# A change to a kernel

A Trainium2 kernel in raw Bass. Each change is traced through the code before it is run; then its result is given, and at the end why.

## The inputs

From the reference program:

~~~python
kernel_name = 'mk_audio_tower_d1_tok_aud1d1024_r4_de934d'
~~~

The reference program's inputs, by name, type and shape:

~~~text
x: float32 [2, 327680]
L0_tok_W: float32 [256, 80]
L0_tok_b: float32 [256]
L0_tok_ln_gamma: float32 [256]
L0_tok_ln_beta: float32 [256]
L0_attn_Wq: float32 [256, 256]
L0_attn_bq: float32 [256]
L0_attn_Wv: float32 [256, 256]
L0_attn_bv: float32 [256]
L0_attn_hyperplanes: float32 [17, 6]
L0_ffn_base_w: float32 [256, 256]
L0_ffn_base_b: float32 [256]
L0_ffn_lora_A: float32 [8, 256, 16]
L0_ffn_lora_B: float32 [8, 16, 256]
L0_ffn_router_w: float32 [8, 256]
L0_ffn_router_b: float32 [8]
~~~

## The kernel

This version passes the check below. Parts that the changes do not touch are left out, as marked.

~~~python
import concourse.bass as bass
from concourse import mybir
from contextlib import ExitStack
FP32, BF16, FP16, INT32 = mybir.dt.float32, mybir.dt.bfloat16, mybir.dt.float16, mybir.dt.int32
ALU = mybir.AluOpType
ACT = mybir.ActivationFunctionType
AX = mybir.AxisListType
BATCH, SEQ, FRAME, HID = 2, 4096, 80, 256
HEADS, DH, BITS = 16, 16, 6
BUCKETS = 1 << BITS
EXPERTS, RANK = 8, 16
TOKENS = BATCH * SEQ
P = 128
GROUP = 512
SUB = GROUP // P
GROUPS = TOKENS // GROUP
FB = HID // P
TT = SEQ // P
HALF = 2048
CHUNK = 1024
MULT = 1536
EXPD = HALF - MULT
BANK = 512
# ... lines 24 to 26 left out
LN_EPS = 1e-5
LORA_SCALE = 2.0
QS = 4.0
SCORE = 1.0 / (QS * QS * HID ** 0.5)
# ... lines 31 to 34 left out
C_SLOTS, P_SLOTS, N_SLOTS = 3, 4, 2
class Steps:
    def __init__(self, eng, sem, base):
        self.eng, self.sem, self.base, self.n = eng, sem, base, 0
    def mark(self, ins):
        ins.then_inc(self.sem, 1)
        self.n += 1
        return self.n
    def wait(self, n):
        self.eng.wait_ge(self.sem, self.base + n)
def audio_tower(nc, x_t, w_tok, gamma, beta, wq_t, bq, wv_t, bv, hyper, hyper_b, base_w_t, base_b, lora_a, lora_b,
                router_t, router_b, eye, powers, head_ones, bucket_of, expert_rows, out, force_general=False):
    q_parts = nc.dram_tensor("q_parts", (2, HID, TOKENS), FP16).ap()
    v_rows = nc.dram_tensor("v_rows", (TOKENS, HID), FP32).ap()
    code_rows = nc.dram_tensor("code_rows", (HEADS, TOKENS), BF16).ap()
    norm_rows = nc.dram_tensor("norm_rows", (HEADS, TOKENS), FP32).ap()
    nu_rows = nc.dram_tensor("nu_rows", (HEADS, BATCH, SEQ), FP16).ap()
    with ExitStack() as ctx:
        def sb(name, shape, dt):
            return ctx.enter_context(nc.sbuf_tensor(name, shape, dt))
        def sem(name):
            return ctx.enter_context(nc.semaphore(name))
# ... lines 57 to 59 left out
        wq_sb = sb("wq_sb", [P, FB, HID], FP32)
        wv_sb = sb("wv_sb", [P, FB, HID], FP32)
        base_sb = sb("base_sb", [P, FB, HID], FP32)
        lora_a_sb = sb("lora_a_sb", [P, FB, EXPERTS * RANK], FP32)
        lora_b_sb = sb("lora_b_sb", [P, HID], FP32)
        router_sb = sb("router_sb", [P, FB, EXPERTS], FP32)
        bq_sb = sb("bq_sb", [P, FB], FP32)
        rows_sb = sb("rows_sb", [1, 2 * HID + EXPERTS + P], FP32)
        bv_row = rows_sb[0:1, 0:HID]
        base_b_row = rows_sb[0:1, HID:2 * HID]
        router_b_row = rows_sb[0:1, 2 * HID:2 * HID + EXPERTS]
        ones_row = rows_sb[0:1, 2 * HID + EXPERTS:]
        eye_sb = sb("eye_sb", [P, P], FP32)
        plane_sb = sb("plane_sb", [P, FB, HEADS * BITS], FP32)
        plane_b = sb("plane_b", [HEADS * BITS, 1], FP32)
        powers_sb = sb("powers_sb", [HEADS * BITS, HEADS], FP16)
        ones_h = sb("ones_h", [P, FB, HEADS], FP32)
        bucket_col = sb("bucket_col", [P, 1], FP32)
        expert_sb = sb("expert_sb", [EXPERTS, P], FP32)
        wait_carrier = sb("wait_carrier", [1, 1], FP32)
        neg_half = sb("neg_half", [P, SUB], FP32)
        hidden = sb("hidden", [P, TOKENS // P, HID], FP32)
# ... lines 82 to 97 left out
        def scratch(at, n, shape=None):
            v = flat[:, at:at + n]
            return v.rearrange("p (a b) -> p a b", b=shape) if shape else v
        def narrow(at, n, rows, dt):
            return coeff[0:rows, :, :].rearrange("p a b -> p (a b)")[:, at:at + n].bitcast(dt)
        x_in = narrow(0, 2 * GROUP, FRAME + 1, FP32)
        y = scratch(0, 1024, HID)
        x1 = scratch(2048, 1024, HID)
        x1t = scratch(3072, 1024, GROUP)
        q32 = scratch(4096, 1024, GROUP)
        sq = scratch(5120, 1024, GROUP)
        v_sb = scratch(6144, 1024, HID)
        q16 = [scratch(7168, 512).bitcast(FP16).rearrange("p (a b) -> p a b", b=GROUP),
               scratch(7680, 512).bitcast(FP16).rearrange("p (a b) -> p a b", b=GROUP)]
        norm_sb = narrow(1024, 2 * GROUP, HEADS, FP32)
        bits = narrow(2048, GROUP, HEADS * BITS, FP16)
        code_sb = narrow(2560, GROUP, HEADS, BF16)
        stats = sb("stats", [P, SUB, 6], FP32)
# ... lines 116 to 122 stand in the diff
        logit = sb("logit", [P, SUB, EXPERTS], FP32)
        ranked = sb("ranked", [P, SUB, 8], FP32)
        e_w = sb("e_w", [P, SUB, EXPERTS], FP32)
        e_mask = sb("e_mask", [P, SUB, EXPERTS], FP32)
        e_sum = sb("e_sum", [P, SUB], FP32)
        e_inv = sb("e_inv", [P, SUB], FP32)
        w_t = narrow(3072, 2 * GROUP, EXPERTS, FP32)
        norms = flat[0:ALL_HEADS, 0:SEQ]
        mids = flat[0:ALL_HEADS, SEQ:2 * SEQ]
        nu16 = narrow(0, SEQ, ALL_HEADS, FP16)
        peak = sb("peak", [32, 32], FP32)
        peak_t = sb("peak_t", [32, 32], FP32)
        peak_all = sb("peak_all", [1, 1], FP32)
        flag = sb("flag", [1, 1], INT32)
        row_max4 = sb("row_max4", [P, 4], FP32)
        row_max = sb("row_max", [P, TT], FP32)
        nu_t = sb("nu_t", [TT, P], FP32)
        nu_t16 = sb("nu_t16", [TT, P], FP16)
        psum = ctx.enter_context(nc.psum_tensor("psum", [P, 8 * BANK], FP32))
        def banks(a, n, shape=None, rows=P):
            v = psum[0:rows, a * BANK:(a + n) * BANK]
            return v.rearrange("p (a b) -> p a b", b=shape) if shape else v
        hp, xtp, qp, vp = banks(0, 2, HID), banks(2, 2, GROUP), banks(4, 2, GROUP), banks(6, 2, HID)
        planes_p, norm_p = banks(0, 1, rows=HEADS * BITS), banks(1, 1, rows=HEADS)
        code_row_p, code_col_p = banks(2, 1, rows=HEADS), banks(3, 1)[:, 0:SUB * HEADS]
        x_slot = [banks(0, 2), banks(2, 2)]
        x_pair, x_single = banks(0, 2), [banks(2, 1), banks(3, 1)]
        x_far, x_near = banks(4, 1), banks(5, 1)
        acc = [banks(6, 1), banks(7, 1)]
        x2tp, logit_p, w_tp = banks(0, 2, GROUP), banks(2, 1)[:, 0:SUB * EXPERTS], banks(3, 1, rows=EXPERTS)
        axt_p, w_exp_p, out_p = banks(4, 1), banks(5, 1), banks(6, 2, HID)
        weights_in = sem("weights_in")
        planes_in = sem("planes_in")
        consts_set = sem("consts_set")
# ... lines 157 to 162 stand in the diff
        gained = sem("gained")
        affine_ready = sem("affine_ready")
        gelu_ready = sem("gelu_ready")
        x1_ready = sem("x1_ready")
        x1t_psum = sem("x1t_psum")
        x1t_ready = sem("x1t_ready")
        q_psum = sem("q_psum")
        v_psum = sem("v_psum")
        q32_ready = sem("q32_ready")
        sq_ready = sem("sq_ready")
        v_ready = sem("v_ready")
        q16_ready = sem("q16_ready")
        planes_psum = sem("planes_psum")
        norm_psum = sem("norm_psum")
        bits_ready = sem("bits_ready")
        codes_psum = sem("codes_psum")
        norm_ready = sem("norm_ready")
        codes_ready = sem("codes_ready")
        q_stored = sem("q_stored")
        v_stored = sem("v_stored")
        code_stored = sem("code_stored")
        norm_stored = sem("norm_stored")
# ... lines 185 to 217 left out
        f_x2 = sem("f_x2")
        f_x2t_psum = sem("f_x2t_psum")
        f_x2t = sem("f_x2t")
# ... lines 221 to 225 left out
        f_wt = sem("f_wt")
        f_wexp_psum = sem("f_wexp_psum")
        f_wexp = sem("f_wexp")
        f_wax = sem("f_wax")
        f_out_psum = sem("f_out_psum")
        f_out = sem("f_out")
        stored = sem("stored")
        WEIGHT_LOADS = 18
        HEAD_LOADS = 15
        PIECE = 512
        PIECES = SEQ // PIECE + 4
        block = ctx.enter_context(nc.Block())
        def lag(eng, s, value):
            if not (isinstance(value, int) and value <= 0):
                eng.wait_ge(s, value)
        def over_groups(eng, body):
# ... lines 242 to 247 stand in the diff
            for dst, src in (
                (wtok_sb[:, :], w_tok),
                (gamma_sb[:, :], gamma.rearrange("(a n) -> a n", a=1).broadcast_to((P, HID))),
                (beta_sb[:, :], beta.rearrange("(a n) -> a n", a=1).broadcast_to((P, HID))),
                (wq_sb[:, :, :], wq_t.rearrange("(c p) n -> p c n", p=P)),
                (wv_sb[:, :, :], wv_t.rearrange("(c p) n -> p c n", p=P)),
                (base_sb[:, :, :], base_w_t.rearrange("(c p) n -> p c n", p=P)),
                (lora_a_sb[:, :, :], lora_a.rearrange("(c p) n -> p c n", p=P)),
                (lora_b_sb[:, :], lora_b),
                (router_sb[:, :, :], router_t.rearrange("(c p) n -> p c n", p=P)),
                (bq_sb[:, :], bq),
                (bv_row, bv.rearrange("(a n) -> a n", a=1)),
                (base_b_row, base_b.rearrange("(a n) -> a n", a=1)),
                (router_b_row, router_b.rearrange("(a n) -> a n", a=1)),
                (eye_sb[:, :], eye),
                (powers_sb[:, :], powers),
                (ones_h[:, :, :], head_ones),
                (bucket_col[:, :], bucket_of),
                (expert_sb[:, :], expert_rows),
            ):
                sp.dma_start(dst, src).then_inc(weights_in, 16)
                n += 1
            assert n == WEIGHT_LOADS
            sp.wait_ge(consts_set, 1)
            for h in range(HEADS):
                f, r = divmod(h * DH, P)
# ... lines 274 to 294 stand in the diff
            sp.wait_ge(code_stored, 16 * GROUPS)
            for b in range(BATCH):
                sp.dma_start(norms[b * HEADS:(b + 1) * HEADS, :], norm_rows[:, b * SEQ:(b + 1) * SEQ]).then_inc(norms_in, 16)
            def operand_rows(k_dst, q_dst, h16, off, s):
                for i in range(4):
                    for dst, part in ((k_dst, i // 2), (q_dst, i % 2)):
                        sp.dma_start(dst[DH * i:DH * (i + 1), :],
                                     q_parts[part, bass.ds(h16, DH), bass.ds(off, SEQ)]).then_inc(s, 16)
            sp.wait_ge(flag_ready, 1)
            wide = sp.value_load(flag[0:1, 0:1], min_val=0, max_val=1)
            with sp.If(wide < 1):
                sp.wait_ge(nu_ready, 1)
                for b in range(BATCH):
                    sp.dma_start(nu_rows[:, b, :], nu16[b * HEADS:(b + 1) * HEADS, :]).then_inc(nu_stored, 16)
                sp.wait_ge(nu_stored, 16 * BATCH)
            with sp.Else():
                with sp.Fori(0, BATCH) as b:
                    with sp.Fori(0, HEADS) as local:
# ... lines 313 to 316 left out
                        sp.dma_start(nu_rows[bass.ds(local, 1), bass.ds(b, 1), :].rearrange("a b (i p) -> (a b i) p", p=P), nu_t16[:, :]).then_inc(nu_stored, 16)
                sp.wait_ge(nu_stored, 16 * ALL_HEADS)
            def load_head(b, local, odd, first=False):
# ... lines 320 to 324 left out
                for i in range(4):
                    sp.dma_start(q_near[odd][DH * i:DH * (i + 1), :, :],
                                 q_parts[i % 2, bass.ds(local * DH, DH), bass.ds(b * SEQ, SEQ)].rearrange("d (a s) -> d a s", a=2)[:, :, MULT:HALF]).then_inc(s, 16)
                sp.dma_start(codes[odd][:, :], code_rows[bass.ds(local, 1), bass.ds(b * SEQ, SEQ)].broadcast_to((P, SEQ))).then_inc(s, 16)
                sp.dma_start(v_op[odd][:, :, 0:DH],
                             v_rows[bass.ds(b * SEQ, SEQ), bass.ds(local * DH, DH)].rearrange("(i p) d -> p i d", p=P)).then_inc(s, 16)
                lag(sp, shift_rows, h * PIECES)
                sp.dma_start(nu_b[P // 2:P, :], nu_rows[bass.ds(local, 1), bass.ds(b, 1), :].rearrange("a b s -> (a b) s").broadcast_to((P // 2, SEQ))).then_inc(s, 16)
            load_head(0, 0, 0, first=True)
            load_head(0, 1, 1, first=True)
            with sp.Fori(1, HEADS // 2) as pair:
                for odd in range(2):
                    load_head(0, pair * 2 + odd, odd)
            with sp.Fori(0, HEADS // 2) as pair:
                for odd in range(2):
                    load_head(1, pair * 2 + odd, odd)
            def out_group(g):
                sp.wait_ge(f_out, g + 1)
                sp.dma_start(out[bass.ds(g * GROUP, GROUP), :].rearrange("(k p) c -> p k c", p=P), out_sb).then_inc(stored, 16)
            with sp.Fori(0, GROUPS) as g:
                out_group(g)
            sp.wait_ge(stored, 16 * GROUPS)
        @block.gpsimd
        def _(pool):
# ... lines 349 to 351 left out
            pool.memset(ones_row, 1.0).then_inc(consts_set, 1)
# ... lines 353 to 357 left out
            def group(g):
                inv_sqrt(g * 2 + 1)
                pool.wait_ge(y_ready, g + 1)
                pool.tensor_tensor(y, y, gamma_sb[:, :].unsqueeze(1).broadcast_to((P, SUB, HID)), ALU.mult).then_inc(gained, 1)
                pool.wait_ge(gained, g + 1)
                pool.tensor_tensor(y, y, beta_sb[:, :].unsqueeze(1).broadcast_to((P, SUB, HID)), ALU.add).then_inc(affine_ready, 1)
                inv_sqrt(g * 2 + 2)
            over_groups(pool, group)
            up = slice(P // 2, P)
            def piece(h, odd, i):
                if i < SEQ // PIECE:
                    to = q_op[odd][up, i * PIECE:(i + 1) * PIECE]
                    pool.tensor_tensor(to, to, nu_b[up, i * PIECE:(i + 1) * PIECE], ALU.mult).then_inc(shift_rows, 1)
# ... lines 371 to 381 left out
            with pool.Fori(0, BATCH) as b:
                with pool.Fori(0, HEADS // 2) as p:
                    pair = b * (HEADS // 2) + p
                    for n in range(STEPS):
                        pool.wait_ge(masked_exp, pair * (2 * STEPS) + (2 * n + 4))
                        to = work[:, n % P_SLOTS, MULT:HALF]
                        pool.tensor_tensor(to, to, near_p[:, n % N_SLOTS, :], ALU.add).then_inc(mixed, 1)
                        if 20 <= n < 20 + PIECES:
                            pool.wait_ge(mixed, pair * STEPS + (n + N_SLOTS + 1))
                            if n == 20:
                                pool.wait_ge(onehots, pair * 2 + 2)
                            piece(pair * 2 + 1, 1, n - 20)
                        if HEAD_STEPS + 20 <= n < HEAD_STEPS + 20 + PIECES:
                            with pool.If(pair < ALL_HEADS // 2 - 1):
                                pool.wait_ge(mixed, pair * STEPS + (n + N_SLOTS + 1))
                                if n == HEAD_STEPS + 20:
                                    pool.wait_ge(onehots, pair * 2 + 3)
                                piece(pair * 2 + 2, 0, n - HEAD_STEPS - 20)
            with pool.Fori(0, GROUPS) as g:
                inv_sqrt(g + 2 * GROUPS + 1)
# ... lines 402 to 410 stand in the diff
                for f in range(FB):
# ... lines 412 to 421 stand in the diff
                act.wait_ge(probs_used, rounds * TT + P_SLOTS + TT)
                act.wait_ge(acc_turned, rounds + 1)
                act.activation(att_sb[:, half, :], acc[half], ACT.Copy).then_inc(acc_copied, 1)
            with act.Fori(0, ALL_HEADS // 2) as pair:
                for n in range(STEPS):
                    act.wait_ge(probs_used, pair * STEPS + (n + 1))
                    act.wait_ge(mixed, pair * STEPS + (n + 1))
                    act.wait_ge(masked_ready, pair * STEPS + (n + 1))
                    act.activation(work[:, n % P_SLOTS, MULT:HALF], x_far, ACT.Exp, scale=FAR * SCORE).then_inc(masked_exp, 1)
                    act.activation(near_p[:, n % N_SLOTS, :], x_near, ACT.Exp, scale=NEAR * SCORE).then_inc(masked_exp, 1)
                    act.wait_ge(scaled, pair * (2 * STEPS) + (2 * n + 5))
                    act.activation(work[:, n % P_SLOTS, 0:MULT], work[:, n % P_SLOTS, 0:MULT], ACT.Exp, scale=SCORE).then_inc(probs_ready, 1)
# ... lines 434 to 459 stand in the diff
                    for f in range(FB):
                        mm = pe.transpose(xtp[:, f, k * P:(k + 1) * P], x1[:, k, f * P:(f + 1) * P], eye_sb[:, :])
                mm.then_inc(x1t_psum, 1)
                pe.wait_ge(x1t_ready, g + 1)
                lag(pe, q32_ready, g * FB)
                for f in range(FB):
                    for c in range(FB):
                        mm = pe.matmul(qp[:, f, :], wq_sb[:, c, f * P:(f + 1) * P], x1t[:, c, :], start=(c == 0), stop=(c == FB - 1))
                mm.then_inc(q_psum, 1)
                lag(pe, v_ready, g)
                for k in range(SUB):
                    for c in range(FB):
                        pe.matmul(vp[:, k, :], x1t[:, c, k * P:(k + 1) * P], wv_sb[:, c, :], start=(c == 0), stop=False)
# ... lines 473 to 479 stand in the diff
                pe.wait_ge(sq_ready, g + 1)
                for f in range(FB):
                    mm = pe.matmul(norm_p, ones_h[:, f, :], sq[:, f, :], start=(f == 0), stop=(f == FB - 1))
                mm.then_inc(norm_psum, 1)
                pe.wait_ge(bits_ready, g + 1)
                pe.matmul(code_row_p, powers_sb[:, :], bits[:, :], start=True, stop=True)
# ... lines 486 to 492 stand in the diff
                pe.wait_ge(gen_zero, 2)
                with pe.Fori(0, ALL_HEADS) as h:
                    with pe.Fori(0, TT) as i:
                        pe.wait_ge(gen_in, h * (8 * 16) + 8 * 16)
                        for c in range(4):
                            n = (h * TT + i) * 4 + c
                            pe.wait_ge(gen_maxed, n + 1)
                            for j in range(2):
                                mm = pe.matmul(x_slot[c % 2][:, j * BANK:(j + 1) * BANK], q_op[0][:, bass.ds(i * P, P)],
                                               k_op[0][:, c * CHUNK + j * BANK:c * CHUNK + (j + 1) * BANK], start=True, stop=True)
                            mm.then_inc(gen_scores, 1)
                    pe.wait_ge(gen_rows, h * TT + TT)
                    pe.transpose(psum[0:TT, 4 * BANK:4 * BANK + P], row_max[:, :], eye_sb[:, :]).then_inc(gen_turned, 1)
            def scores(pair, n):
                odd, half, t = n // HEAD_STEPS, n // TT % 2, n % TT
                keys = k_op[odd][:, t * P:(t + 1) * P]
                pe.wait_ge(scaled, pair * (2 * STEPS) + (2 * n + 2))
                for j in range(2):
                    q0 = half * HALF + j * BANK
                    mm = pe.matmul(x_pair[:, j * BANK:(j + 1) * BANK], keys, q_op[odd][:, q0:q0 + BANK], start=True, stop=True)
                mm.then_inc(pair_ready, 1)
# ... lines 514 to 521 left out
            def values(pair, n):
# ... lines 523 to 527 left out
                for j in range(4):
                    mm = pe.matmul(acc[half][32 * j:32 * (j + 1), :], v_op[odd][:, t, :], work[:, n % P_SLOTS, j * BANK:(j + 1) * BANK],
                                   start=(t == 0), stop=(t == TT - 1), tile_position=(0, 32 * j))
                mm.then_inc(probs_used, 1)
            def turn(rounds, half):
                pe.wait_ge(acc_copied, rounds + 1)
                for i in range(4):
                    mm = pe.transpose(acc[half][:, i * P:(i + 1) * P], att_sb[:, half, i * P:(i + 1) * P], eye_sb[:, :])
                mm.then_inc(acc_turned, 1)
# ... lines 537 to 540 left out
            with pe.Fori(0, ALL_HEADS // 2) as pair:
                for n in range(STEPS):
                    if n + 2 == HEAD_STEPS:
                        pe.wait_ge(shift_rows, pair * (2 * PIECES) + 2 * PIECES)
                    if n + 2 < STEPS:
                        scores(pair, n + 2)
                        values(pair, n)
                        masked_scores(pair, n + 2)
                    else:
                        if n + 2 == STEPS:
                            with pe.If(pair < ALL_HEADS // 2 - 1):
                                pe.wait_ge(shift_rows, pair * (2 * PIECES) + 3 * PIECES)
                                scores(pair + 1, 0)
                        values(pair, n)
                        with pe.If(pair < ALL_HEADS // 2 - 1):
                            if n + 1 == STEPS:
                                scores(pair + 1, 1)
                            masked_scores(pair + 1, n + 2 - STEPS)
# ... lines 559 to 565 stand in the diff
                        mm = pe.transpose(x2tp[:, f, k * P:(k + 1) * P], x2[:, k, f * P:(f + 1) * P], eye_sb[:, :])
# ... lines 567 to 594 stand in the diff
                apart(s)
                for k in range(SUB):
                    at = s.mark(dve.bn_stats(stats[:, k, :], src(k)))
                s.wait(at)
                apart(s)
                for k in range(SUB):
                    at = s.mark(dve.bn_aggr(mv[:, k, :], stats[:, k, :]))
                s.wait(at)
                dve.tensor_scalar(var_e[:, :], mv[:, :, 1], eps, None, ALU.add).then_inc(var_ready, 1)
            def normalise(s, dst, src, done):
                for k in range(SUB):
                    ins = dve.tensor_scalar(dst(k), src(k), mv[:, k, 0:1], rstd[:, k:k + 1], ALU.subtract, ALU.mult)
                    if k < SUB - 1:
                        s.mark(ins)
                ins.then_inc(done, 1)
            for i in range(2):
                dve.memset(v_op[i][:, :, :], 0.0).then_inc(vec, 1)
            dve.memset(peak[:, :], 0.0).then_inc(vec, 1)
            dve.wait_ge(vec, 3)
            for i in range(2):
                dve.memset(v_op[i][:, :, DH:DH + 1], 1.0).then_inc(vec, 1)
            dve.wait_ge(vec, 5)
# ... lines 617 to 636 stand in the diff
                lag(dve, norm_stored, g * 16)
# ... lines 638 to 648 stand in the diff
            dve.wait_ge(peak_ready, 1)
            s.wait(s.mark(dve.transpose(peak_t[:, :], peak[:, :])))
            s.wait(s.mark(dve.tensor_reduce(peak_all[:, :], peak_t[0:1, :], AX.X, ALU.max)))
            s.wait(s.mark(dve.tensor_scalar(peak_all[:, :], peak_all[:, :], -1.0 if force_general else SAFE, None, ALU.is_le)))
            dve.tensor_scalar(flag[:, :], peak_all[:, :], -1.0, 1.0, ALU.mult, ALU.add).then_inc(flag_ready, 1)
            dve.wait_ge(mids_ready, 1)
            s.wait(s.mark(dve.tensor_tensor(mids, mids, norms, ALU.add)))
            s.wait(s.mark(dve.tensor_scalar(mids, mids, 0.5 / NEAR, None, ALU.mult)))
            s.wait(s.mark(dve.tensor_single_scalar(mids.bitcast(INT32), mids.bitcast(INT32), KEEP_5_BITS, ALU.bitwise_and)))
            dve.tensor_copy(nu16, mids).then_inc(nu_ready, 1)
            dve.wait_ge(nu_ready, 1)
            VEC2 = VEC1 + s.n
            wide = dve.value_load(flag[0:1, 0:1], min_val=0, max_val=1)
            with dve.If(wide > 0):
                dve.memset(x_slot[0], 0.0).then_inc(gen_maxed, 1)
                dve.memset(x_slot[1], 0.0).then_inc(gen_maxed, 1)
# ... lines 665 to 667 left out
                with dve.Fori(0, ALL_HEADS) as h:
                    with dve.Fori(0, TT) as i:
# ... lines 670 to 674 left out
                        dve.tensor_reduce(row_max[:, bass.ds(i, 1)], row_max4[:, :], AX.X, ALU.max).then_inc(gen_rows, 1)
                        dve.wait_ge(gen_rows, h * TT + i + 1)
                    dve.wait_ge(gen_turned, h + 1)
                    g2 = Steps(dve, gen_vec, h * 2)
                    g2.wait(g2.mark(dve.tensor_scalar(nu_t[:, :], psum[0:TT, 4 * BANK:4 * BANK + P], 1.0625 / FAR, None, ALU.mult)))
                    g2.wait(g2.mark(dve.tensor_single_scalar(nu_t[:, :].bitcast(INT32), nu_t[:, :].bitcast(INT32), KEEP_5_BITS, ALU.bitwise_and)))
# ... lines 681 to 697 left out
            def onehot(nth, odd, b, local):
# ... lines 699 to 702 left out
                dve.tensor_scalar(q_near[odd][up, :, :], last, bucket_col[up, 0:1], -BIG, ALU.not_equal, ALU.mult).then_inc(key_hots, 1)
                dve.tensor_scalar(far_add[up, :, :], last, bucket_col[up, 0:1], -BIG, ALU.is_equal, ALU.mult).then_inc(key_hots, 1)
                dve.tensor_scalar(q_op[odd][up, :], codes[odd][up, :], bucket_col[up, 0:1], NEAR, ALU.is_equal, ALU.subtract).then_inc(onehots, 1)
                dve.tensor_copy(code_col[odd][:, :], code_cols[:, bass.ds(b * TT, TT), bass.ds(local, 1)].rearrange("p i a -> p (i a)")).then_inc(code_col_ready, 1)
# ... lines 707 to 712 left out
            def attended(rounds, half, b, local):
                turned = acc[half].rearrange("p (i j d) -> p j i d", j=4, d=32)
                inv = inv_den[:, :].rearrange("p (j i) -> p j i", j=4)
                dve.wait_ge(acc_turned, rounds + 3)
                dve.reciprocal(inv, turned[:, :, :, DH]).then_inc(att_steps, 1)
                dve.wait_ge(att_steps, rounds * 2 + 3)
                dve.tensor_tensor(att_tok[:, :, :].rearrange("p (j i) d -> p j i d", j=4), turned[:, :, :, 0:DH],
                                  inv.unsqueeze(3).broadcast_to((P, 4, 4, DH)), ALU.mult).then_inc(acc_free, 1)
                dve.wait_ge(acc_free, rounds + 3)
                rows = hidden[:, bass.ds(b * TT + half * 16, 16), bass.ds(local * DH, DH)]
                dve.tensor_tensor(rows, rows, att_tok[:, :, :], ALU.add).then_inc(att_steps, 1)
            onehot(0, 0, 0, 0)
            def scale(pair, n, tile, q0, width):
                dve.tensor_tensor(work[:, n % P_SLOTS, q0:q0 + width], tile, coeff[:, n % C_SLOTS, q0:q0 + width], ALU.mult).then_inc(scaled, 1)
# ... lines 727 to 743 left out
                        with dve.Else():
                            with dve.If(b > 0):
                                attended(pair * 4 - 1, 1, 0, HEADS - 1)
                    if n == 12:
                        onehot(pair, 1, b, p * 2 + 1)
                    if n == HEAD_STEPS + 12:
                        with dve.If(p < HEADS // 2 - 1):
                            onehot(pair + 1, 0, b, (p * 2 + 2) & (HEADS - 1))
                        with dve.Else():
                            with dve.If(b < 1):
                                onehot(pair + 1, 0, 1, 0)
                    if n % TT == 6 and n > TT:
                        r = n // TT - 1
                        attended(pair * 4 + r, r % 2, b, p * 2 + r // 2)
            with dve.Fori(0, BATCH) as b:
# ... lines 759 to 770 stand in the diff
                for k in range(SUB):
                    at = s.mark(dve.max(ranked[:, k, :], logit[:, k, :]))
                s.wait(at)
                dve.tensor_tensor(e_w[:, :, :], logit[:, :, :], ranked[:, :, 0:1].broadcast_to((P, SUB, EXPERTS)), ALU.subtract).then_inc(f_diff, 1)
                at = s.mark(dve.tensor_tensor(e_mask[:, :, :], logit[:, :, :], ranked[:, :, 1:2].broadcast_to((P, SUB, EXPERTS)), ALU.is_ge))
                dve.wait_ge(f_exp, g + 1)
                s.wait(at)
                s.wait(s.mark(dve.tensor_tensor(e_mask[:, :, :], e_w[:, :, :], e_mask[:, :, :], ALU.mult)))
# ... lines 779 to 791 stand in the diff
    from concourse import mybir as _mybir
    from concourse.bass_utils import run_bass_kernel_spmd as _run
    x = inputs["x"]
    lay = _np.ascontiguousarray
    head_ones = _np.zeros((P, FB, HEADS), _np.float32)
    for h in range(HEADS):
        f, r = divmod(h * DH, P)
        head_ones[r:r + DH, f, h] = 1.0
    powers = _np.kron(_np.eye(HEADS), 2.0 ** _np.arange(BITS)[:, None]).astype(_np.float16)
    arrays = {
        "x_t": lay(_np.reshape(x, (TOKENS, FRAME)).T),
        "w_tok": lay(_np.concatenate([_np.asarray(inputs["L0_tok_W"]).T, _np.asarray(inputs["L0_tok_b"])[None]])),
        "gamma": inputs["L0_tok_ln_gamma"],
        "beta": inputs["L0_tok_ln_beta"],
        "wq_t": lay(_np.asarray(inputs["L0_attn_Wq"]).T),
        "bq": _np.reshape(inputs["L0_attn_bq"], (FB, P)).T,
# ... lines 808 to 813 left out
        "lora_a": lay(_np.reshape(_np.transpose(inputs["L0_ffn_lora_A"], (1, 0, 2)), (HID, EXPERTS * RANK))),
        "lora_b": lay(_np.reshape(inputs["L0_ffn_lora_B"], (EXPERTS * RANK, HID))),
# ... lines 816 to 821 left out
        "expert_rows": _np.kron(_np.eye(EXPERTS), _np.ones((1, RANK))).astype(_np.float32),
# ... lines 823 to 830 left out
~~~

## The check

Each version is built for the chip and then run in the instruction-level simulator with its race detector on. The run must end, and the outputs must be finite and agree with the reference within bounds. A version can fail by a data race, a semaphore race, a deadlock, NaN or inf, wrong values, a read of memory that it has not written, or a refusal by the build. The simulator fills memory that was never written with NaN and refuses most reads of bytes that still belong to an earlier tile.

## Change 1, to the kernel above

~~~diff
--- before.py
+++ after.py
@@ -116,7 +116,7 @@
         mv = sb("mv", [P, SUB, 2], FP32)
         var_e = sb("var_e", [P, SUB], FP32)
         rstd = sb("rstd", [P, SUB], FP32)
-        x2, x2t = y, scratch(1024, 1024, GROUP)
+        x2, x2t = y, [scratch(1024, 1024, GROUP), scratch(4096, 1024, GROUP)]
         wax = scratch(2048, 512)
         w_exp = scratch(2560, 512)
         out_sb = scratch(3072, 1024, HID)
@@ -157,6 +157,8 @@
         x_loaded = sem("x_loaded")
         tok_ready = sem("tok_ready")
         vec = sem("vec")
+        vec_b = sem("vec_b")
+        route = sem("route")
         var_ready = sem("var_ready")
         rstd_ready = sem("rstd_ready")
         y_ready = sem("y_ready")
@@ -242,6 +244,20 @@
             body(0)
             with eng.Fori(1, GROUPS) as g:
                 body(g)
+        def two_stages(eng, ahead, both, behind):
+            ahead(0)
+            both(0)
+            with eng.Fori(1, GROUPS - 1) as g:
+                both(g)
+            behind(GROUPS - 1)
+        def after_groups(eng, body):
+            body(0, 0, 2)
+            body(1, 1, 2)
+            with eng.Fori(1, GROUPS // 2 - 1) as two:
+                body(two * 2, 0, 2)
+                body(two * 2 + 1, 1, 2)
+            body(GROUPS - 2, 0, 1)
+            body(GROUPS - 1, 1, 0)
         @block.sync
         def _(sp):
             n = 0
@@ -274,21 +290,26 @@
                 sp.dma_start(plane_sb[r:r + DH, f, h * BITS:(h + 1) * BITS], hyper[0:DH, :]).then_inc(planes_in, 16)
                 sp.dma_start(plane_b[h * BITS:(h + 1) * BITS, :], hyper_b).then_inc(planes_in, 16)
             sp.wait_ge(consts_set, 3)
-            def group(g):
+            def load_group(g):
                 lag(sp, tok_ready, g)
                 sp.dma_start(x_in[0:FRAME, :], x_t[:, bass.ds(g * GROUP, GROUP)]).then_inc(x_loaded, 16)
-                def leave(g):
-                    sp.wait_ge(v_ready, g + 1)
-                    sp.wait_ge(q16_ready, g + 1)
-                    sp.wait_ge(norm_ready, g + 1)
-                    sp.dma_start(v_rows[bass.ds(g * GROUP, GROUP), :].rearrange("(k p) c -> p k c", p=P), v_sb).then_inc(v_stored, 16)
-                    for part in range(2):
-                        sp.dma_start(q_parts[part, :, bass.ds(g * GROUP, GROUP)].rearrange("(f p) s -> p f s", p=P), q16[part]).then_inc(q_stored, 16)
-                    sp.dma_start(norm_rows[:, bass.ds(g * GROUP, GROUP)], norm_sb[:, :]).then_inc(norm_stored, 16)
-                    sp.wait_ge(codes_ready, g + 1)
-                    sp.dma_start(code_rows[:, bass.ds(g * GROUP, GROUP)], code_sb[:, :]).then_inc(code_stored, 16)
+            def leave(g):
+                sp.wait_ge(v_ready, g + 1)
+                sp.wait_ge(q16_ready, g + 1)
+                sp.wait_ge(norm_ready, g + 1)
+                sp.wait_ge(codes_ready, g + 1)
+                sp.dma_start(v_rows[bass.ds(g * GROUP, GROUP), :].rearrange("(k p) c -> p k c", p=P), v_sb).then_inc(v_stored, 16)
+                for part in range(2):
+                    sp.dma_start(q_parts[part, :, bass.ds(g * GROUP, GROUP)].rearrange("(f p) s -> p f s", p=P), q16[part]).then_inc(q_stored, 16)
+                sp.dma_start(norm_rows[:, bass.ds(g * GROUP, GROUP)], norm_sb[:, :]).then_inc(norm_stored, 16)
+                sp.dma_start(code_rows[:, bass.ds(g * GROUP, GROUP)], code_sb[:, :]).then_inc(code_stored, 16)
+            load_group(0)
+            load_group(1)
+            with sp.Fori(0, GROUPS - 2) as g:
+                load_group(g + 2)
                 leave(g)
-            over_groups(sp, group)
+            leave(GROUPS - 2)
+            leave(GROUPS - 1)
             sp.wait_ge(norm_stored, 16 * GROUPS)
             sp.wait_ge(v_stored, 16 * GROUPS)
             sp.wait_ge(q_stored, 32 * GROUPS)
@@ -402,9 +423,10 @@
         @block.scalar
         def _(act):
             act.wait_ge(weights_in, 16 * WEIGHT_LOADS)
-            def group(g):
+            def gelu(g):
                 act.wait_ge(affine_ready, g + 1)
                 act.activation(hidden[:, bass.ds(g * SUB, SUB), :], y, ACT.Gelu).then_inc(gelu_ready, 1)
+            def queries(g):
                 act.wait_ge(x1t_psum, g + 1)
                 act.activation(x1t, xtp, ACT.Copy).then_inc(x1t_ready, 1)
                 act.wait_ge(q_psum, g + 1)
@@ -412,10 +434,18 @@
                     act.activation(q32[:, f, :], qp[:, f, :], ACT.Identity, bias=bq_sb[:, f:f + 1]).then_inc(q32_ready, 1)
                 act.wait_ge(q32_ready, g * FB + FB)
                 act.activation(sq, q32, ACT.Square, scale=QS).then_inc(sq_ready, 1)
+            def group_values(g):
                 act.wait_ge(v_psum, g + 1)
                 lag(act, v_stored, g * 16)
                 act.activation(v_sb, vp, ACT.Copy).then_inc(v_ready, 1)
-            over_groups(act, group)
+            def both(g):
+                queries(g)
+                gelu(g + 1)
+                group_values(g)
+            def behind(g):
+                queries(g)
+                group_values(g)
+            two_stages(act, gelu, both, behind)
             act.wait_ge(peak_ready, 1)
             act.activation(mids, norms, ACT.Sqrt, scale=peak[:, 0:1]).then_inc(mids_ready, 1)
             def copy_acc(rounds, half):
@@ -434,26 +464,40 @@
                     if n % TT == 3 and n > TT:
                         copy_acc(pair * 4 + (n // TT - 1), (n // TT - 1) % 2)
                 copy_acc(pair * 4 + 3, 1)
-            with act.Fori(0, GROUPS) as g:
+            def turned(g, par):
                 act.wait_ge(f_x2t_psum, g + 1)
-                act.activation(x2t, x2tp, ACT.Copy).then_inc(f_x2t, 1)
+                act.activation(x2t[par], x2tp, ACT.Copy).then_inc(f_x2t, 1)
+            def route_exp(g):
                 act.wait_ge(f_diff, g + 1)
                 act.activation(e_w[:, :, :], e_w[:, :, :], ACT.Exp).then_inc(f_exp, 1)
+            def weights_turned(g):
                 act.wait_ge(f_wt_psum, g + 1)
                 act.activation(w_t[:, :], w_tp, ACT.Copy).then_inc(f_wt, 1)
+            def weights_wide(g):
                 act.wait_ge(f_wexp_psum, g + 1)
                 act.activation(w_exp, w_exp_p, ACT.Copy).then_inc(f_wexp, 1)
+            def after(g, par, more):
+                weights_turned(g)
+                if more:
+                    turned(g + 1, 1 - par)
+                    route_exp(g + 1)
+                weights_wide(g)
+            turned(0, 0)
+            route_exp(0)
+            after_groups(act, after)
         @block.tensor
         def _(pe):
             pe.wait_ge(weights_in, 16 * WEIGHT_LOADS)
             pe.wait_ge(consts_set, 4)
             pe.wait_ge(planes_in, 32 * HEADS)
-            def group(g):
+            def tokens(g):
                 pe.wait_ge(x_loaded, g * 16 + 16)
-                lag(pe, norm_ready, g)
+                lag(pe, y_ready, g)
+                lag(pe, norm_ready, g - 1)
                 for k in range(SUB):
                     mm = pe.matmul(hp[:, k, :], x_in[:, k * P:(k + 1) * P], wtok_sb[:, :], start=True, stop=True)
                 mm.then_inc(tok_ready, 1)
+            def project(g, ahead):
                 pe.wait_ge(x1_ready, g + 1)
                 lag(pe, codes_ready, g)
                 for k in range(SUB):
@@ -473,7 +517,7 @@
                     mm = pe.matmul(vp[:, k, :], ones_row, bv_row, start=False, stop=True)
                 mm.then_inc(v_psum, 1)
                 pe.wait_ge(q32_ready, g * FB + FB)
-                pe.wait_ge(y_ready, g + 1)
+                pe.wait_ge(y_ready, g + 1 + ahead)
                 for f in range(FB):
                     mm = pe.matmul(planes_p, plane_sb[:, f, :], q32[:, f, :], start=(f == 0), stop=(f == FB - 1))
                 mm.then_inc(planes_psum, 1)
@@ -486,7 +530,10 @@
                 for k in range(SUB):
                     mm = pe.matmul(code_col_p[:, k * HEADS:(k + 1) * HEADS], bits[:, k * P:(k + 1) * P], powers_sb[:, :], start=True, stop=True)
                 mm.then_inc(codes_psum, 1)
-            over_groups(pe, group)
+            def both(g):
+                tokens(g + 1)
+                project(g, 1)
+            two_stages(pe, tokens, both, lambda g: project(g, 0))
             pe.wait_ge(flag_ready, 1)
             wide = pe.value_load(flag[0:1, 0:1], min_val=0, max_val=1)
             with pe.If(wide > 0):
@@ -559,7 +606,7 @@
                     if n % TT == 4 and n > TT:
                         turn(pair * 4 + (n // TT - 1), (n // TT - 1) % 2)
                 turn(pair * 4 + 3, 1)
-            with pe.Fori(0, GROUPS) as g:
+            def route_scores(g, par):
                 pe.wait_ge(f_x2, g + 1)
                 for k in range(SUB):
                     for f in range(FB):
@@ -567,28 +614,37 @@
                 mm.then_inc(f_x2t_psum, 1)
                 pe.wait_ge(f_x2t, g + 1)
                 for k in range(SUB):
+                    to = logit_p[:, k * EXPERTS:(k + 1) * EXPERTS]
                     for c in range(FB):
-                        pe.matmul(logit_p[:, k * EXPERTS:(k + 1) * EXPERTS], x2t[:, c, k * P:(k + 1) * P], router_sb[:, c, :], start=(c == 0), stop=False)
-                    mm = pe.matmul(logit_p[:, k * EXPERTS:(k + 1) * EXPERTS], ones_row, router_b_row, start=False, stop=True)
+                        pe.matmul(to, x2t[par][:, c, k * P:(k + 1) * P], router_sb[:, c, :], start=(c == 0), stop=False)
+                    mm = pe.matmul(to, ones_row, router_b_row, start=False, stop=True)
                 mm.then_inc(f_logits, 1)
-                for c in range(FB):
-                    pe.matmul(axt_p, lora_a_sb[:, c, :], x2t[:, c, :], start=(c == 0), stop=(c == FB - 1))
+            def after(g, par, more):
                 pe.wait_ge(f_w, g + 1)
                 for k in range(SUB):
                     mm = pe.transpose(w_tp[:, k * P:(k + 1) * P], e_w[:, k, :], eye_sb[:, :])
                 mm.then_inc(f_wt_psum, 1)
+                if more:
+                    route_scores(g + 1, 1 - par)
+                for c in range(FB):
+                    pe.matmul(axt_p, lora_a_sb[:, c, :], x2t[par][:, c, :], start=(c == 0), stop=(c == FB - 1))
                 pe.wait_ge(f_wt, g + 1)
                 pe.matmul(w_exp_p, expert_sb[:, :], w_t[:, :], start=True, stop=True).then_inc(f_wexp_psum, 1)
-                pe.wait_ge(f_wax, g + 1)
+                lag(pe, f_out, g)
                 for k in range(SUB):
                     for c in range(FB):
-                        pe.matmul(out_p[:, k, :], x2t[:, c, k * P:(k + 1) * P], base_sb[:, c, :], start=(c == 0), stop=False)
+                        pe.matmul(out_p[:, k, :], x2t[par][:, c, k * P:(k + 1) * P], base_sb[:, c, :], start=(c == 0), stop=False)
                     pe.matmul(out_p[:, k, :], ones_row, base_b_row, start=False, stop=False)
+                    if k == 0:
+                        pe.wait_ge(f_wax, g + 1)
                     mm = pe.matmul(out_p[:, k, :], wax[:, k * P:(k + 1) * P], lora_b_sb[:, :], start=False, stop=True)
                 mm.then_inc(f_out_psum, 1)
+            route_scores(0, 0)
+            after_groups(pe, after)
         @block.vector
         def _(dve):
-            PRO, EPI = 28, 23
+            LN_STEPS = 2 + 2 * SUB + SUB - 1
+            ROUTE_STEPS = SUB + 6
             def apart(s):
                 s.mark(dve.memset(wait_carrier[:, :], 0.0))
             def norm_stats(s, src, eps):
@@ -617,20 +673,29 @@
             dve.wait_ge(planes_in, 32 * HEADS)
             dve.wait_ge(weights_in, 16 * WEIGHT_LOADS)
             VEC0 = 5
-            def group(g):
-                s = Steps(dve, vec, g * PRO + VEC0)
+            def hidden_rows(g):
+                return lambda k: hidden[:, bass.ds(g * SUB + k, 1), :].rearrange("p a c -> p (a c)")
+            def tokens(g):
+                s = Steps(dve, vec, g * (2 * LN_STEPS) + VEC0)
                 dve.wait_ge(tok_ready, g + 1)
                 norm_stats(s, lambda k: hp[:, k, :], LN_EPS)
                 dve.wait_ge(rstd_ready, g * 2 + 1)
                 normalise(s, lambda k: y[:, k, :], lambda k: hp[:, k, :], y_ready)
+                assert s.n == LN_STEPS
+            def attention_input(g):
+                s = Steps(dve, vec, g * (2 * LN_STEPS) + (VEC0 + LN_STEPS))
                 dve.wait_ge(gelu_ready, g + 1)
-                norm_stats(s, lambda k: hidden[:, bass.ds(g * SUB + k, 1), :].rearrange("p a c -> p (a c)"), LN_EPS)
+                norm_stats(s, hidden_rows(g), LN_EPS)
                 dve.wait_ge(rstd_ready, g * 2 + 2)
-                normalise(s, lambda k: x1[:, k, :], lambda k: hidden[:, bass.ds(g * SUB + k, 1), :].rearrange("p a c -> p (a c)"), x1_ready)
+                normalise(s, lambda k: x1[:, k, :], hidden_rows(g), x1_ready)
+                assert s.n == LN_STEPS
+            def split_queries(g):
                 dve.wait_ge(q32_ready, g * FB + FB)
                 lag(dve, q_stored, g * 32)
-                s.wait(s.mark(dve.tensor_scalar(q16[0], q32, QS, None, ALU.mult)))
+                dve.tensor_scalar(q16[0], q32, QS, None, ALU.mult).then_inc(vec_b, 1)
+                dve.wait_ge(vec_b, g * 2 + 1)
                 dve.scalar_tensor_tensor(q16[1], q32, QS, q16[0], ALU.mult, ALU.subtract).then_inc(q16_ready, 1)
+            def buckets(g):
                 dve.wait_ge(planes_psum, g + 1)
                 dve.tensor_scalar(bits[:, :], planes_p, plane_b[:, 0:1], 0.0, ALU.add, ALU.is_ge).then_inc(bits_ready, 1)
                 dve.wait_ge(norm_psum, g + 1)
@@ -638,11 +703,21 @@
                 dve.tensor_copy(norm_sb[:, :], norm_p).then_inc(norm_ready, 1)
                 dve.wait_ge(codes_psum, g + 1)
                 lag(dve, code_stored, g * 16)
-                s.mark(dve.tensor_copy(code_sb[:, :], code_row_p))
+                dve.tensor_copy(code_sb[:, :], code_row_p).then_inc(vec_b, 1)
                 dve.tensor_copy(code_cols[:, bass.ds(g * SUB, SUB), :], code_col_p.rearrange("p (k h) -> p k h", h=HEADS)).then_inc(codes_ready, 1)
-                assert s.n == PRO
-            over_groups(dve, group)
-            VEC1 = VEC0 + PRO * GROUPS
+            def ahead(g):
+                tokens(g)
+                attention_input(g)
+            def both(g):
+                tokens(g + 1)
+                split_queries(g)
+                attention_input(g + 1)
+                buckets(g)
+            def behind(g):
+                split_queries(g)
+                buckets(g)
+            two_stages(dve, ahead, both, behind)
+            VEC1 = VEC0 + 2 * LN_STEPS * GROUPS
             s = Steps(dve, vec, VEC1)
             dve.wait_ge(norms_in, 16 * BATCH)
             dve.tensor_reduce(peak[:, 0:1], norms, AX.X, ALU.max).then_inc(peak_ready, 1)
@@ -759,12 +834,14 @@
                 with dve.Fori(0, HEADS // 2) as p:
                     head_pair(b * (HEADS // 2) + p, b, p)
             attended(2 * ALL_HEADS - 1, 1, 1, HEADS - 1)
-            def after(g):
-                s = Steps(dve, vec, g * EPI + VEC2)
-                rows = lambda k: hidden[:, bass.ds(g * SUB + k, 1), :].rearrange("p a c -> p (a c)")
-                norm_stats(s, rows, LN_EPS)
+            def experts_input(g):
+                s = Steps(dve, vec, g * LN_STEPS + VEC2)
+                norm_stats(s, hidden_rows(g), LN_EPS)
                 dve.wait_ge(rstd_ready, g + 2 * GROUPS + 1)
-                normalise(s, lambda k: x2[:, k, :], rows, f_x2)
+                normalise(s, lambda k: x2[:, k, :], hidden_rows(g), f_x2)
+                assert s.n == LN_STEPS
+            def routing(g):
+                s = Steps(dve, route, g * ROUTE_STEPS)
                 dve.wait_ge(f_logits, g + 1)
                 s.wait(s.mark(dve.tensor_copy(logit[:, :, :], logit_p.rearrange("p (k e) -> p k e", e=EXPERTS))))
                 apart(s)
@@ -779,13 +856,21 @@
                 s.wait(s.mark(dve.tensor_reduce(e_sum[:, :], e_mask[:, :, :], AX.X, ALU.add)))
                 s.wait(s.mark(dve.reciprocal(e_inv[:, :], e_sum[:, :])))
                 dve.scalar_tensor_tensor(e_w[:, :, :], e_mask[:, :, :], LORA_SCALE, e_inv[:, :].unsqueeze(2).broadcast_to((P, SUB, EXPERTS)), ALU.mult, ALU.mult).then_inc(f_w, 1)
+                assert s.n == ROUTE_STEPS
+            def after(g, par, more):
+                if more:
+                    routing(g + 1)
                 dve.wait_ge(f_wexp, g + 1)
                 dve.tensor_tensor(wax, axt_p, w_exp, ALU.mult).then_inc(f_wax, 1)
+                if more == 2:
+                    experts_input(g + 2)
                 dve.wait_ge(f_out_psum, g + 1)
                 lag(dve, stored, g * 16)
                 dve.tensor_tensor(out_sb, out_p, hidden[:, bass.ds(g * SUB, SUB), :], ALU.add).then_inc(f_out, 1)
-                assert s.n == EPI
-            over_groups(dve, after)
+            experts_input(0)
+            routing(0)
+            experts_input(1)
+            after_groups(dve, after)
 def kernel(**inputs):
     import numpy as _np
     import concourse.bacc as _bacc
~~~

### Trace

1. The diff, in order.
 - `x2t` becomes two buffers, flat 1024..2047 and 4096..5119.
 - New semaphores `vec_b` and `route`.
 - New drivers `two_stages` and `after_groups`.
 - SP: `load_group` runs ahead of `leave`; the `codes_ready` wait moves before the stores.
 - ACT: `gelu(g+1)` sits between `queries(g)` and `group_values(g)`. The epilogue splits into `turned`, `route_exp`, `weights_turned`, `weights_wide`.
 - PE: `tokens(g+1)` (banks 0-1) goes ahead of `project(g)`; waits on `y_ready` and `norm_ready` change. In the epilogue `route_scores(g+1)` precedes group g's LoRA and output matmuls, and the `f_wax` wait moves inside k == 0.
 - DVE: same skew; step counts are redone with `LN_STEPS` and `ROUTE_STEPS`.

2. Trip counts. GROUPS = 8192/512 = 16. `two_stages` runs both(0), both(1..14), behind(15), so the ahead part covers 1..15. SP loads 0, 1, then 2..15 beside leaves 0..13, then leaves 14, 15. `after_groups` runs 0, 1, then two = 1..6 gives 2..13, then 14 with more=1 and 15 with more=0. `experts_input` runs 0, 1, then 2..15; `routing` runs 0, then 1..15. Nothing is skipped or doubled.

3. Step counts. `norm_stats` marks 1+4+1+4 = 10 and `normalise` marks 3, so 13 = `2 + 2 * SUB + SUB - 1`. Old PRO was 26 plus two marks now on `vec_b`, making 28. Routing marks copy, apart, four max, mask, mult, reduce, reciprocal: 10 = `SUB + 6`, and 13+10 is the old EPI 23. On `vec`, tokens(1) starts at 5+26 = 31, exactly where attention_input(0) left it. tokens(15) starts at 395, and VEC1 = 421. `vec_b` rises by two per group; split(0) waits 1, split(1) waits 3, split(15) waits 31, each met by its own q16[0] write. All incrementers are DVE, so no wait has two suppliers.

4. Can tokens(g+1) overwrite live bank 0 or 1? For g = 0 it waits `y_ready` >= 1, so hp(0) has been read; the norm lag is 0, with nothing in planes_p or norm_p yet. For g = 7 it waits y_ready >= 8 and norm_ready >= 7, so norm_p(6) was copied, and planes_p(6) was read earlier on the FIFO DVE queue. The other direction is `pe.wait_ge(y_ready, g + 1 + ahead)`: project(7) waits for 9, so hp(8) has been read before planes_p(7) lands. project(15) uses ahead 0 and waits 16, the final value. Banks 2-3 keep `lag(pe, codes_ready, g)`.

5. Can DVE tokens(g+1) overwrite `y` before gelu(g) reads it? attention_input(g) comes first on DVE and waits `gelu_ready` >= g+1. Closed. x1 written by attention_input(g+1) needs transposes of x1(g) finished. split_queries(g) waits `q32_ready` = 2g+2, which follows q_psum, which PE issues after those transposes.

6. Can ACT queries(g+1) overwrite q32 while DVE split_queries(g) still reads it? ACT needs q_psum g+2, PE needs x1_ready g+2, and DVE raises that after split_queries(g) in both(g). PE's planes(g) and norm(g) matmuls precede project(g+1), so sq is also free.

7. Do mv and rstd survive the closer spacing? The last attention normalise(0) raises only x1_ready, then tokens(1) starts. bn_aggr waits for the new bn_stats marks, and ScalarE/VectorE queues are strict FIFO in the Trainium skill's PSUM page, so the old normalise precedes those marks. The hazard is write-after-read, not the stale read-after-write that the skill warns of. Pool rewrites rstd only after the later var_ready; var_e is protected by the rstd_ready wait. Pool's 2g+1, 2g+2 sequence matches DVE's tokens(g), attention_input(g).

8. Prologue deadlock? Middle trip g = 7: PE tokens(8) needs norm_ready 7 from DVE buckets(6), issued before DVE both(7). PE project(7) needs x1_ready 8 from both(6). DVE tokens(8) comes first in both(7), Pool supplies affine, ACT queries(7) waits only on PE and on its own `q32_ready`, then gelu(8) frees DVE's attention_input(8), then buckets(7) gives PE bits_ready 8. SP load_group(9) waits tok_ready 9, i.e. tokens(8), which needs group 6's norm; its store buffers were freed by leave(5), already issued. The chain closes.

9. Do DMA counts mix transfers in flight? x load(g+1) waits tok_ready g+1, which follows PE's full x_loaded wait for g. v store(g) follows v_ready g+1, written after `lag(act, v_stored, g * 16)`. q_stored uses 32g, and norm and code counters have the same one-group lag. Full counts therefore name landed data, as the skill's DMA page requires. Moving the code wait earlier only delays the stores.

10. Epilogue storage: x2 0..1023, x2t[0] 1024..2047, wax 2048..2559, w_exp 2560..3071, out_sb 3072..4095, x2t[1] 4096..5119. No overlap. x2t[1] replaces attention work data, but `turned(1,1)` waits f_x2t_psum 2 from PE, after all its value matmuls. Reuse: turned(g+1) replaces x2t of g-1, and f_x2t_psum g+2 follows PE's output matmuls of g-1. Parity holds: body(14,0), body(15,1).

11. Is e_w overwritten early by routing(g+1)? It waits f_logits g+2. PE issues `pe.transpose(w_tp...)` for g before route_scores(g+1), so that count implies the read finished. x2: experts_input(g+2) follows routing(g+1), hence transposes of x2(g+1) are finished; experts_input(1) follows routing(0). These readers are covered.

12. Epilogue PSUM. logit_p(g+1), bank 2: PE waited f_w g+1, after DVE's copy. x2tp(g+1): f_x2t g+1 was waited. w_tp(g): f_wt g. axt_p(g), bank 4, and w_exp_p(g), bank 5: f_wax g was waited in after(g-1), and it follows f_wexp g. out_p(g): `lag(pe, f_out, g)`. At g = 0, f_x2 1 already follows DVE's last `attended` read of acc banks 6-7. Each k accumulation finishes before the next start in its bank, so the mid-group `f_wax` wait loses no partial sum. wax is read only after that wait; DVE's rewrite for g follows f_out_psum g. w_exp is likewise behind f_wax g, and w_t behind PE order through f_wt_psum g+1.

13. Epilogue deadlock? Trip 5: PE waits f_w 6, from routing(5) in DVE after(4). route_scores(6) needs f_x2 7, produced by experts_input(6) in after(4) before its f_out_psum wait. ACT does weights_turned(5), turned(6), route_exp(6); DVE routing(6) supplies f_diff 7. ACT then supplies f_wexp 6, DVE f_wax 6, PE finishes. Trip 15 has no forward part and needs only f_w 16, produced by routing(15) in after(14). The chain closes at both ends.

14. Legality: new accesses are PE, ACT and DVE ones already of legal shape; only the SBUF address and issue order change. No SBUF allocation is added. The bodies of inv_sqrt and the `work`/`coeff` declarations are left out, but the callers' numbering is consistent.

15. No fault was found. The riskiest access is tokens(g+1) writing banks 0-1 beside planes and norms; `lag(pe, norm_ready, g - 1)` and `pe.wait_ge(y_ready, g + 1 + ahead)` close its two directions. The forecast is a pass, with small doubt over unprinted helpers.

Verdict before the run: it passes the check (chance of passing: 88 in 100).

### Result

The version passed the check.

## Why change 1 passed

A near version failed with a data race:

~~~text
PsumBankConflict: PSUM bank conflict (core 0): PE WRITE(psum) and the earlier DVE READ(psum) both use PSUM bank 0, partitions 0-31, and nothing orders them: the earlier instruction is DVE instruction #8 and engine PE is only synchronized with DVE instructions through #0.
Prior Instruction I-5799 : DVE BNStats out=[dt.float32@stats_set+6:[[24, 128], [1, 6]]] in=[dt.float32@psum_set+256:[[4096, 128], [1, 256]]]  update:S[vec]++1
[cut]
~~~

From that version to this one:

~~~diff
--- before.py
+++ after.py
@@ -493,4 +493,5 @@
             def tokens(g):
                 pe.wait_ge(x_loaded, g * 16 + 16)
+                lag(pe, y_ready, g)
                 lag(pe, norm_ready, g - 1)
                 for k in range(SUB):
~~~

The easiest break is PE's first early group. `both(0)` calls `tokens(1)` before `project(0, 1)`, and both token groups use `hp`, banks 0 and 1. DVE may still be reading group 0 there. `lag(pe, norm_ready, g - 1)` becomes a lag of 0 for group 1, which emits no wait, and `x_loaded` only shows that the input has landed. `lag(pe, y_ready, g)` makes PE wait for `y_ready` >= 1, raised by the last `normalise` read of `hp`.

The near version lacks exactly that line. Its message names a PE write against DVE #8, a BNStats reading `psum_set+256` in bank 0, with PE synchronized through #0. Five memsets, the `apart` memset and two `bn_stats` make 8, so the read is k = 1 of group 0. The PE write is not printed in the message; it is likely `tokens(1)`.

From `tokens(2)` on, the line repeats an earlier wait: `project(0, 1)` already waits for `y_ready` 2, and `project(6, 1)` for 8 before `tokens(8)`. Those waits also keep planes and norms off an unread `hp`.

The rule is in the message and in the Trainium skill's PSUM page: two engines on one bank and quadrant must be ordered.

On a chip. No chip run of this version is shown, and a pass in the simulator leaves that open.

The trace in hindsight. The forecast was right. Step 4 decided it, with "For g = 0 it waits `y_ready` >= 1".

Step 15 is incomplete. `lag(pe, norm_ready, g - 1)` and the `project` wait do "close its two directions" against planes and norms, but they do not protect group 0's `hp` from `tokens(1)`. The near version has both lines and still races: for `tokens(1)` the first lag is 0 and the second wait comes later. `lag(pe, y_ready, g)`, which step 4 names and step 15 omits, closes it.

Step 13 is false in "needs only f_w 16": trip 15 on PE also waits for `f_wt` 16, `f_out` 15 and `f_wax` 16. All are supplied, so its conclusion stands.

Steps 7 and 10 leaned on the unprinted `inv_sqrt` body and `work` declaration. The pass settles those doubts for the simulator only.

To carry over. When a software-pipelined PE stage is moved a group ahead, check its first early trip separately for a wait on the previous group's last PSUM reader, because a lag of 0 emits nothing and the waits inside the later stage have not yet been issued.
